# A change to a kernel

A Trainium2 kernel in raw Bass. Each change is traced through the code before it is run; then its result is given, and at the end why.

## The inputs

From the reference program:

~~~python
kernel_name = 'mk_early_fusion_d1_tok_img1024_r4_8daf4b'
~~~

The reference program's inputs, by name, type and shape:

~~~text
x: float32 [32, 3, 96, 96]
txt: float32 [32, 32, 256]
L0_tok_ln1_g: float32 [768]
L0_tok_ln1_b: float32 [768]
L0_tok_W_proj: float32 [768, 256]
L0_tok_b_proj: float32 [256]
L0_tok_ln2_g: float32 [256]
L0_tok_ln2_b: float32 [256]
L0_tok_cls_token: float32 [1, 1, 256]
L0_tok_pos_emb: float32 [1, 37, 256]
L0_attn_q_w: float32 [16, 64, 256]
L0_attn_q_b: float32 [16, 1, 64]
L0_attn_k_w: float32 [16, 64, 256]
L0_attn_k_b: float32 [16, 1, 64]
L0_attn_v_w: float32 [16, 64, 256]
L0_attn_v_b: float32 [16, 1, 64]
L0_attn_l_w: float32 [256, 1024]
L0_attn_l_b: float32 [1, 256]
L0_ffn_w_g: float32 [256, 8]
L0_ffn_c_fc: float32 [8, 256, 1024]
L0_ffn_c_proj: float32 [8, 1024, 256]
~~~

## The kernel

This version passes the check below. Parts that the changes do not touch are left out, as marked.

~~~python
from contextlib import ExitStack
import concourse.bass as bass
from concourse import mybir
F32 = mybir.dt.float32
F32R = mybir.dt.float32r
BF16 = mybir.dt.bfloat16
I32 = mybir.dt.int32
U32 = mybir.dt.uint32
ALU = mybir.AluOpType
ACT = mybir.ActivationFunctionType
AX = mybir.AxisListType.X
BATCH, SEQ, D = 32, 69, 256
NPATCH, NTXT, PD = 36, 32, 768
HEADS, HD = 16, 64
NEXP, FF, TOPK = 8, 1024, 2
# ... lines 16 to 20 left out
KD = D // 128
KP = PD // 128
KF = FF // 128
PAIRS = HEADS // 2
PT = BATCH * NPATCH // 128
PIECE = 3 * HEADS * HD // 6
VALUE_PIECES = (0, 4)
PAIR_PIECES = (1, 2, 3, 5)
A_LN = 3
PBUF = 5
WARM = 4
NOW = 3
BPG = 4
GROUPS = BATCH // BPG
GT = BPG * SEQ
TPG = 3
TR = GT // TPG
TILES = GROUPS * TPG
NQKV = 3 * PAIRS
VCOLS = PIECE
VTILES = 2 * TPG
UNITS = 2 * BPG
BANKS = 5
EARLY = 4
LEAD = 2
RING = 4
EACH = 2 * BPG
ALL = UNITS * GROUPS
ROW = D + 1 + NEXP
# ... lines 50 to 56 left out
PICKS = 11
# ... lines 58 to 86 left out
VALUE_RUNS = [[run for run in runs(0, SEQ) if run[3] == t] for t in range(TPG)]
def pair_columns(u, j):
    at = PAIR_PIECES[u // 2] * PIECE + (2 * (u % 2) + j) * 128
    return slice(at, at + 128)
# ... lines 91 to 97 stand in the diff
    def of(self, f):
        if self.k is None:
            return f(self.i)
        return self.k * (f(self.i + self.span) - f(self.i)) + f(self.i)
# ... lines 102 to 110 left out
def wait(eng, sem, step, f):
    assert step.k is None or f(step.i) >= 0
    if step.k is not None or f(step.i) > 0:
        eng.wait_ge(sem, step.of(f))
def wait_apart(eng, sem, step, f):
    wait(eng, sem, step, f)
    if step.k is not None:
        eng.nop(nofuse=True)
# ... lines 119 to 126 stand in the diff
              ("table", last, 0)]
    return {use: (n % BANKS, n // BANKS + 1) for n, use in enumerate(order)}
# ... lines 129 to 137 stand in the diff
    blocks = [("qkv", m + LEAD, j) for j in range(2)] if m + LEAD < ALL else []
# ... lines 139 to 144 stand in the diff
    if g >= 1 and u == 2:
        uses += [("ytr", g - 1, n) for n in range(2)]
    uses += [("value", n, 0) for n in value_tiles(m)]
    if g >= 1 and u == (7 if g + 1 < GROUPS else 6):
        uses += [("rank", g - 1, 0)]
    if g >= 1 and u in (0, 1):
        uses += [("proj", g - 1, u)]
    if g >= 2 and u == 3:
# ... lines 153 to 160 stand in the diff
    USE = bank_uses()
    x2_dram = nc.dram_tensor("token_rows", (TOKENS, ROW), F32, kind="Internal").ap()
    ctx = ExitStack()
    with ctx:
        def sb(name, shape, dt=F32, stack=ctx):
            return stack.enter_context(nc.sbuf_tensor(name, shape, dt))
        def sem(name):
            return ctx.enter_context(nc.semaphore(name))
        pair = [ctx.enter_context(nc.psum_tensor(f"pair{i}", [128, 2, 512], F32)) for i in range(2)]
        lone = [ctx.enter_context(nc.psum_tensor(f"lone{i}", [128, 512], F32)) for i in range(2)]
        vt_ps = ctx.enter_context(nc.psum_tensor("vt_ps", [128, 512], F32))
        shared = [pair[1][:, 0, :], pair[1][:, 1, :], lone[1], lone[0], vt_ps]
        ct_ps = ctx.enter_context(nc.psum_tensor("ct_ps", [128, 512], F32))
        ident = sb("ident", [128, 128])
        held = sb("held", [128, TILES * D])
        rows = held[0:TR, :].rearrange("p (t d) -> p t d", d=D)
        xg = [held[0:XR, i * XT * ROW:(i + 1) * XT * ROW].rearrange("p (t n) -> p t n", n=ROW) for i in range(2)]
        ids = sb("ids", [TR, TILES, 1], I32)
        parts_of = sb("parts_of", [TR, TILES, PARTS])
# ... lines 180 to 184 left out
        minus1 = sb("minus1", [128, TPG])
# ... lines 186 to 190 left out
        sent = sb("sent", [TR, TPG, ROW])
# ... lines 192 to 198 left out
        e_gap = sb("e_gap", [TR, TPG])
        denom = sb("denom", [TR, TPG])
        prob = sb("prob", [TR, TOPK, TPG])
        part = sb("part", [TR, TOPK, TPG, NEXP])
        chosen = sb("chosen", [TR, TPG, TOPK, NEXP])
# ... lines 204 to 219 left out
        bmem = ctx.enter_context(ExitStack())
# ... lines 221 to 223 left out
        wl_lo = sb("wl_lo", [128, PAIRS, D], F32R, bmem)
        qk_all = sb("qk_all", [128, RING, 2, GT], F32, bmem)
        qkv = [qk_all[:, i, :, :] for i in range(RING)]
        with ExitStack() as rmem:
            raw0 = sb("raw0", [128, PAIRS * D + KP * D + 3 * PD], F32, rmem)
# ... lines 229 to 235 stand in the diff
        bq_sb = sb("bq_sb", [128, 2 * PAIRS], F32, bmem)
        bv_sb = sb("bv_sb", [TR, HEADS * HD], F32, bmem)
        bl_sb = sb("bl_sb", [128, KD], F32, bmem)
        wg_sb = sb("wg_sb", [128, KD, NEXP], F32, bmem)
        wg_mid = sb("wg_mid", [128, KD, NEXP], F32, bmem)
        part_of = sb("part_of", [128, 128], F32, bmem)
        z_stat = sb("z_stat", [128, 6], F32, bmem)
# ... lines 243 to 250 stand in the diff
            pT_lo0 = sb("pT_lo0", [128, KP, 128], F32R, amem)
            a_stat = sb("a_stat", [128, 2, 6], F32, amem)
# ... lines 253 to 261 left out
            spin = sb("spin", [128, D], BF16, amem)
        flat0 = raw0[:, :]
# ... lines 264 to 270 stand in the diff
        wp_raw = flat0[:, at:at + KP * D].rearrange("p (k n) -> p k n", k=KP)
        at += KP * D
# ... lines 273 to 276 left out
        with ExitStack() as smem:
# ... lines 278 to 283 left out
            m_mv = sb("m_mv", [TR, TPG, 2], F32, smem)
            m_rs = sb("m_rs", [TR, TPG], F32, smem)
# ... lines 286 to 305 left out
        s_const, s_wp, s_gain, s_bp, s_small, s_wll, s_pos, s_ident, s_class, s_text = (
            sem(n) for n in ("s_const", "s_wp", "s_gain", "s_bp", "s_small", "s_wll", "s_pos", "s_ident", "s_class", "s_text"))
        s_texts = sem("s_texts")
        s_wql = [sem(f"s_wql{i}") for i in range(6)]
        s_patch = [sem(f"s_patch{i}") for i in range(PBUF)]
        s_rows = [sem(f"s_rows{i}") for i in range(4)]
        s_spin, s_zeros, s_half, s_masks, s_n_rs, s_m_rs = (
            sem(n) for n in ("s_spin", "s_zeros", "s_half", "s_masks", "s_n_rs", "s_m_rs"))
        s_a_ln, s_a_std, s_z_rs, s_turned, s_stat, s_pT, s_pT_hi, s_pT_lo, s_z, s_z1, s_z_ln, s_zmul, s_zrow = (
            sem(n) for n in ("s_a_ln", "s_a_std", "s_z_rs", "s_turned", "s_stat", "s_pT", "s_pT_hi", "s_pT_lo", "s_z", "s_z1", "s_z_ln",
                             "s_zmul", "s_zrow"))
        s_wp_hi, s_wp_lo, s_wq_hi, s_wq_lo, s_wq_lo2, s_wl_hi, s_wl_lo, s_gb, s_cs, s_sums = (
            sem(n) for n in ("s_wp_hi", "s_wp_lo", "s_wq_hi", "s_wq_lo", "s_wq_lo2", "s_wl_hi", "s_wl_lo", "s_gb", "s_cs", "s_sums"))
        s_full = [sem(f"s_full{i}") for i in range(BANKS)]
        s_free = [sem(f"s_free{i}") for i in range(BANKS)]
        s_h, s_n_ln, s_xn, s_xT_hi, s_xT_lo = (sem(n) for n in ("s_h", "s_n_ln", "s_xn", "s_xT_hi", "s_xT_lo"))
# ... lines 322 to 328 stand in the diff
                             "s_prob", "s_ids", "s_sent"))
# ... lines 330 to 336 stand in the diff
        s_xe, s_xe_hi, s_xe_lo, s_mid, s_gelu, s_act_hi, s_act_lo, s_y, s_yrow, s_added = (
            sem(n) for n in ("s_xe", "s_xe_hi", "s_xe_lo", "s_mid", "s_gelu", "s_act_hi", "s_act_lo", "s_y", "s_yrow", "s_added"))
        y_banks = [lone[0], lone[1], pair[0][:, 0, :], pair[0][:, 1, :], lone[0], lone[1]]
# ... lines 340 to 347 left out
        def _(sp):
            def load_patch(i):
                sp.dma_start(patch[i], patches[i]).then_inc(s_patch[i], 16)
            def load_wq(n):
                w = slice(n * PIECE, (n + 1) * PIECE)
                sp.dma_start(wq_raw[:, :, w], w_qkv.rearrange("(k p) n -> p k n", p=128)[:, :, w]).then_inc(s_wql[n], 16)
            def move_rows(i):
                sp.wait_ge(s_zrow, i + 1)
                for n, m, t, r in PATCH_RUNS[i]:
                    sp.dma_start(rows[r:r + m, t, :], z_row[i % 4][n:n + m, :]).then_inc(s_rows[i % 4], 16)
            sp.dma_start(ident[:, :], ident_in).then_inc(s_ident, 16)
# ... lines 359 to 396 left out
            sp.dma_start(parts_of[:, :, :], id_parts).then_inc(s_parts, 16)
            move_rows(PT - 1)
            out_tile = out.rearrange("(t p) d -> p t d", p=TR)
            def store_h(g):
                sp.wait_ge(s_h2, g + 1)
                sp.dma_start(out_tile[:, g * TPG:(g + 1) * TPG, :], h2[:, :, :]).then_inc(s_h2_out, 16)
            def move_values(n):
                g, k = divmod(n, VTILES)
                h, t = divmod(k, TPG)
                if g >= 1 and t == 0:
                    sp.wait_ge(s_val, UNITS * (g - 1) + (h + 1) * UNITS // 2)
                if n == TPG:
                    sp.wait_ge(s_wq_lo, 6)
                    sp.wait_ge(s_wq_lo2, 6)
# ... lines 411 to 425 stand in the diff
                sp.dma_start(raw_pj[:, :, :], c_proj[e].rearrange("o (k p) n -> p (o k) n", p=128)).then_inc(s_pjl, 16)
            bank, n = USE[("qkv", ALL - 1, 1)]
            sp.wait_ge(s_full[bank], n)
# ... lines 429 to 432 left out
            sp.wait_ge(s_ids, GROUPS)
            sp.wait_ge(s_x2, GROUPS)
            sp.dma_start(x2_tile[:, t, 0:D + 1], sent[:, :, 0:D + 1]).then_inc(s_last, 16)
            sp.wait_ge(s_prob, 6 * (GROUPS - 1) + 3)
            sp.dma_start(x2_tile[:, t, D + 1:], sent[:, :, D + 1:]).then_inc(s_last, 16)
            store_h(GROUPS - 1)
            def stage_d(st):
                if st.i + 1 < NEXP:
                    nxt = st.of(lambda i: i + 1)
                    if st.i == 0 and st.k is None:
                        sp.wait_ge(s_xg[0][1], 16 * XT // 2)
                    wait_apart(sp, s_fc_lo, st, lambda i: 4 * (i + 1))
                    load_fc(bass.ds(nxt, 1))
                    wait_apart(sp, s_pj_lo, st, lambda i: 4 * (i + 1))
# ... lines 447 to 451 left out
        def _(pool):
# ... lines 453 to 480 left out
            def root(rs, st, ready, f, done):
                wait(pool, ready, st, f)
                pool.tensor_tensor(rs, rs, half[0:rs.shape[0], 0:rs.shape[1]], ALU.pow).then_inc(done, 1)
# ... lines 484 to 498 left out
            def low_wq(n):
                w = slice(n * PIECE, (n + 1) * PIECE)
                pool.wait_ge(s_wq_hi, n + 1)
                pool.tensor_tensor(wq_lo[:, 0, w], wq_raw[:, 0, w], f32(wq_hi[:, 0, w]), ALU.subtract).then_inc(s_wq_lo, 1)
# ... lines 503 to 505 left out
            def root_in(st, shift):
                root(n_rs[:, :], st, s_n_ln, lambda i: 3 * (i + shift + 1), s_n_rs)
# ... lines 508 to 537 left out
            def root_mid(st, shift):
                if st.i + shift >= 1:
                    wait_apart(pool, s_sent, st, lambda i: 16 * (i + shift))
                root(m_rs[:, :], st, s_m_ln, lambda i: 3 * (i + shift + 1), s_m_rs)
                g = st.of(lambda i: i + shift)
                t = slice(g * TPG, (g + 1) * TPG) if st.k is None else bass.ds(g * TPG, TPG)
                pool.tensor_copy(sent[:, :, D:D + 1].bitcast(I32), ids[:, t, :]).then_inc(s_ids, 1)
            def widen(st, shift):
                wait(pool, s_pick, st, lambda i: PICKS * (i + shift + 1))
                pool.tensor_tensor(gap[:, :], best[:, 1, :], best[:, 0, :], ALU.subtract).then_inc(s_gap, 1)
            def weigh_values(m):
# ... lines 549 to 555 stand in the diff
                    pool.wait_ge(s_ctx, m - 1)
                v = value_rows[h][:, :, :, n * 128:(n + 1) * 128]
                for k in range(2):
                    done = pool.tensor_tensor(
# ... lines 560 to 564 left out
            def weigh(st, shift):
                def before(n):
                    wait(pool, s_prob, st, lambda i: 6 * (i + shift) + n)
                wait(pool, s_egap, st, lambda i: i + shift + 1)
                pool.tensor_tensor(denom[:, :], e_gap[:, :], minus1[0:TR, :], ALU.subtract).then_inc(s_prob, 1)
                before(1)
                pool.tensor_tensor(prob[:, 0, :], denom[:, :], minus1[0:TR, :], ALU.pow).then_inc(s_prob, 1)
                before(2)
                pool.tensor_tensor(prob[:, 1, :], prob[:, 0, :], e_gap[:, :], ALU.mult).then_inc(s_prob, 1)
                before(3)
                for k in range(TOPK):
                    pool.tensor_tensor(part[:, k, :, :], chosen[:, :, k, :],
                                       prob[:, k, :].unsqueeze(2).broadcast_to([TR, TPG, NEXP]), ALU.mult).then_inc(s_prob, 1)
                before(5)
                pool.tensor_tensor(sent[:, :, D + 1:], part[:, 0, :, :], part[:, 1, :, :], ALU.add).then_inc(s_prob, 1)
            def store_x2(st, shift):
                wait(pool, s_prob, st, lambda i: 6 * (i + shift + 1))
                wait(pool, s_ids, st, lambda i: i + shift + 1)
                wait_apart(pool, s_x2, st, lambda i: i + shift + 1)
                g = st.of(lambda i: i + shift)
                pool.dma_start(x2_tile[:, bass.ds(g * TPG, TPG), :], sent[:, :, :]).then_inc(s_sent, 16)
            def spread(st, shift):
                def before(n):
                    wait(pool, s_spread, st, lambda i: SPREAD * (i + shift) + n)
# ... lines 589 to 600 left out
                if st.i + shift >= 1:
                    bank, nth = use("table", st, shift - 1, 0)
                    wait(pool, s_free[bank], st, nth)
                pool.tensor_tensor(in_spot[:, :, :, :],
                                   chosen[:, :, :, :].rearrange("p t k e -> p (t k) e").unsqueeze(3)
# ... lines 606 to 635 stand in the diff
                weigh_values(UNITS * g + 1)
                weigh_values(UNITS * g + 2)
                if before:
                    root_mid(st, -1)
# ... lines 640 to 644 left out
                if g == 0:
                    pool.wait_ge(s_masks, 13)
# ... lines 647 to 652 stand in the diff
                if more:
                    weigh_values(UNITS * g + 7)
                if before:
# ... lines 656 to 660 left out
            pool.wait_ge(s_h2, GROUPS - 3)
            for i in range(2):
# ... lines 663 to 669 stand in the diff
                p = (st.i + shift) % 2
                if st.k is not None or st.i + shift > 0:
                    pool.memset(xg[p][:, :, D:D + 1].bitcast(I32), FAR).then_inc(s_blank, 1)
# ... lines 673 to 680 left out
            pool.wait_ge(s_sent, 16 * (GROUPS - 1))
            pool.wait_ge(s_last, 32)
# ... lines 683 to 697 left out
        def _(act):
# ... lines 699 to 710 left out
            def scale_rows(i):
                z = z_row[i % 4][:, :]
                act.wait_ge(s_z1, i + 1)
                act.wait_ge(s_z_rs, i + 1)
                act.activation(z, z, ACT.Copy, scale=z_rs[i % 2][:, 0:1]).then_inc(s_zmul, 1)
# ... lines 716 to 723 left out
            def put_qkv(m, j):
# ... lines 725 to 727 left out
                act.activation(qkv[m % RING][:, j, :], shared[bank][:, 0:GT], ACT.Identity,
                               bias=bq_sb[:, c:c + 1]).then_inc(s_free[bank], 1)
# ... lines 730 to 742 left out
            def put_y(st, shift, blocks=range(KD)):
                for c in blocks:
                    bank, nth = use("proj", st, shift, c)
                    wait(act, s_full[bank], st, nth)
                    act.activation(yT[:, c, :], shared[bank][:, 0:GT], ACT.Identity,
                                   bias=bl_sb[:, c:c + 1]).then_inc(s_free[bank], 1)
# ... lines 749 to 761 left out
            for i in range(PT):
# ... lines 763 to 775 left out
                if i == 5:
                    act.dma_start(bq_sb[:, :], b_qkv).then_inc(s_const, 16)
                    act.dma_start(bv_sb[:, :], b_v.broadcast_to([TR, HEADS * HD])).then_inc(s_const, 16)
# ... lines 779 to 782 left out
                if i >= PT - 2:
                    act.wait_ge(s_wll, 16)
                    w = slice((i - PT + 2) * 4, (i - PT + 3) * 4)
                    act.activation(wl_hi[:, w, :], wl_raw[:, w, :], ACT.Copy).then_inc(s_wl_hi, 1)
            act.wait_ge(s_const, 64)
            for m in range(LEAD):
                for j in range(2):
                    put_qkv(m, j)
                if m == 0:
                    scale_rows(PT - 1)
            put_exp(Step(-1), UNITS - 1)
            def take_rows():
                act.wait_ge(s_m_ln, 3 * (GROUPS - 1) + 1)
                for n, (a, b) in enumerate(((0, 1), (1, TPG))):
                    bank, nth = USE[("ytr", GROUPS - 1, n)]
                    copied = act.activation(h2[:, a:b, :], shared[bank][0:TR, 0:(b - a) * D].rearrange("p (t d) -> p t d", d=D),
                                            ACT.Copy).then_inc(s_free[bank], 1)
                bank, nth = USE[("ytr", GROUPS - 1, 0)]
                act.wait_ge(s_free[bank], nth)
                bank, nth = USE[("ytr", GROUPS - 1, 1)]
                act.wait_ge(s_free[bank], nth)
                act.sem_inc(s_h2, 1)
            def unit(m):
                g, u = divmod(m, UNITS)
                if m >= 1:
# ... lines 808 to 814 stand in the diff
                if m + LEAD < ALL:
                    put_qkv(m + LEAD, 0)
                    put_qkv(m + LEAD, 1)
# ... lines 818 to 822 left out
                unit(m)
# ... lines 824 to 830 stand in the diff
                w = slice(q * FF // 4, (q + 1) * FF // 4)
# ... lines 832 to 846 left out
            def put_first(h):
                a, b = HALVES[h]
                for c in range(KD):
                    act.wait_ge(s_xe, KD * h + c + 1)
                    act.activation(xe_hi[:, c, a:b], (vt_ps, ct_ps)[c][:, 0:b - a], ACT.Copy).then_inc(s_xe_hi, 1)
# ... lines 852 to 881 left out
        def _(dve):
# ... lines 883 to 921 left out
            def norm_in(st, shift):
                src = rows_of(st, shift)
                wait(dve, s_h, st, lambda i: i + shift + 1)
                for t in range(TPG):
                    stats = dve.bn_stats(n_stat[:, t, :], src[t])
                stats.then_inc(s_n_ln, 1)
                wait_apart(dve, s_n_ln, st, lambda i: 3 * (i + shift) + 1)
                for t in range(TPG):
                    stats = dve.bn_aggr(n_mv[:, t, :], n_stat[:, t, :])
                stats.then_inc(s_n_ln, 1)
                wait(dve, s_n_ln, st, lambda i: 3 * (i + shift) + 2)
                dve.tensor_scalar(n_rs[:, :], n_mv[:, :, 1], EPS, None, ALU.add).then_inc(s_n_ln, 1)
# ... lines 934 to 944 left out
            def low_xT(st, shift):
                for c in range(KD):
                    bank, nth = use("xt", st, shift, c)
                    wait(dve, s_xT_hi, st, lambda i: KD * (i + shift) + c + 1)
                    dve.tensor_tensor(xT_lo[(st.i + shift) % 2][:, c, :], shared[bank][:, 0:GT],
                                      f32(xT_hi[(st.i + shift) % 2][:, c, :]), ALU.subtract)\
                        .then_inc(s_xT_lo, 1)
                    dve.wait_ge(s_xT_lo, st.of(lambda i: KD * (i + shift) + c + 1))
                    dve.sem_inc(s_free[bank], 1)
# ... lines 954 to 963 left out
            def sum_exp(st, u):
                wait(dve, s_exp, st, lambda i: UNITS * i + u + 1)
                dve.tensor_reduce(zsum[:, :], expo[u % 2][:, :, :], AX, ALU.add).then_inc(s_zs, 1)
                wait(dve, s_zs, st, lambda i: UNITS * i + u + 1)
                wait(dve, s_val, st, lambda i: UNITS * i + u - 1)
# ... lines 969 to 975 stand in the diff
                dve.wait_ge(s_val, ALL - 1)
                v = value_rows[1][:, :, :, 3 * 128:]
                for k in range(2):
                    done = dve.tensor_tensor(
                        vals[u % 2][:, 4 * k:4 * k + 4, :].rearrange("s (b e) d -> s b e d", e=2),
                        v[:, k, :, :].rearrange("s b (e d) -> s b e d", e=2),
                        zinv[u % 2][:, :].rearrange("s (e k b) -> s k b e", e=2, k=2)[:, k, :, :].unsqueeze(3)
                        .broadcast_to([SEQ, 2, 2, HD]), ALU.mult)
# ... lines 984 to 995 stand in the diff
                dve.tensor_tensor(ctx_lo[st.i % 2][:, u, :], ct_ps[:, 0:GT], f32(ctx_hi[st.i % 2][:, u, :]), ALU.subtract).then_inc(s_c_lo, 1)
            def middle_gates():
                bank, nth = USE[("mean", 0, 0)]
                dve.wait_ge(s_full[bank], nth)
                dve.tensor_tensor(wg_mid[:, :, :], wg_sb[:, :, :],
                                  shared[bank][:, 0:NEXP].unsqueeze(1).broadcast_to([128, KD, NEXP]), ALU.subtract)\
                    .then_inc(s_free[bank], 1)
            def norm_last():
                last = GROUPS - 1
# ... lines 1005 to 1010 left out
                stats.then_inc(s_m_ln, 1)
                dve.wait_ge(s_m_ln, 3 * last + 1)
                for t in range(TPG):
                    stats = dve.bn_aggr(m_mv[:, t, :], m_stat[:, t, :])
                stats.then_inc(s_m_ln, 1)
# ... lines 1016 to 1021 stand in the diff
                g = st.of(lambda i: i + shift)
                parts = ((0, 1), (1, TPG))
                for n, (a, b) in enumerate(parts):
# ... lines 1025 to 1027 left out
                    dve.tensor_tensor(h2[:, a:b, :], shared[bank][0:TR, 0:(b - a) * D].rearrange("p (t d) -> p t d", d=D),
                                      src, ALU.add).then_inc(s_free[bank], 1)
            def norm_mid(st, shift):
                for n in range(2):
                    bank, nth = use("ytr", st, shift, n)
                    wait(dve, s_free[bank], st, nth)
                dve.sem_inc(s_h2, 1)
                for t in range(TPG):
                    stats = dve.bn_stats(m_stat[:, t, :], h2[:, t, :])
                stats.then_inc(s_m_ln, 1)
                wait_apart(dve, s_m_ln, st, lambda i: 3 * (i + shift) + 1)
                for t in range(TPG):
                    stats = dve.bn_aggr(m_mv[:, t, :], m_stat[:, t, :])
                stats.then_inc(s_m_ln, 1)
                wait(dve, s_m_ln, st, lambda i: 3 * (i + shift) + 2)
                dve.tensor_scalar(m_rs[:, :], m_mv[:, :, 1], EPS, None, ALU.add).then_inc(s_m_ln, 1)
            def norm_mid_end(st, shift):
                wait(dve, s_m_rs, st, lambda i: i + shift + 1)
                wait(dve, s_h2, st, lambda i: i + shift + 1)
                for t in range(TPG):
                    done = dve.tensor_scalar(sent[:, t, 0:D], h2[:, t, :], m_mv[:, t, 0:1], m_rs[:, t:t + 1],
                                             ALU.subtract, ALU.mult)
                done.then_inc(s_x2, 1)
# ... lines 1051 to 1057 left out
            def pick(st, shift, k):
# ... lines 1059 to 1063 left out
                def before(n):
                    wait(dve, s_pick, st, lambda i: PICKS * (i + shift) + n)
# ... lines 1066 to 1099 left out
            def put_place(st, shift):
                every_choice = [TR, TPG * TOPK, XT + 1]
                def before(n):
                    wait(dve, s_place, st, lambda i: PLACED * (i + shift) + n)
# ... lines 1104 to 1113 left out
            def put_row(st, shift):
                bank, nth = use("rank", st, shift, 0)
                def before(n):
                    wait(dve, s_place, st, lambda i: PLACED * (i + shift) + n)
# ... lines 1118 to 1131 left out
            def low_wq(n):
                w = slice(n * PIECE, (n + 1) * PIECE)
                dve.wait_ge(s_wq_hi, n + 1)
                dve.tensor_tensor(wq_lo[:, 1, w], wq_raw[:, 1, w], f32(wq_hi[:, 1, w]), ALU.subtract).then_inc(s_wq_lo2, 1)
# ... lines 1136 to 1138 left out
            dve.tensor_scalar(gain_bias[:, :, 0], g1_sb[:, :], -1.0, None, ALU.mult).then_inc(s_gb, 1)
            dve.tensor_copy(gain_bias[:, :, 1], b1_sb[:, :]).then_inc(s_gb, 1)
            for k in range(KP):
                dve.wait_ge(s_wp_hi, k + 1)
                dve.scalar_tensor_tensor(wp_lo[:, k, :], wp_raw[:, k, :], g1_sb[:, k:k + 1], f32(wp_hi[:, k, :]),
                                         ALU.mult, ALU.subtract).then_inc(s_wp_lo, 1)
# ... lines 1145 to 1147 left out
            dve.tensor_tensor(sums[:, :], lone[1][0:2, 0:D], bp_sb[:, :], ALU.add).then_inc(s_sums, 1)
            for i in range(PT):
# ... lines 1150 to 1159 left out
                if i == PT - 1:
                    low_xT(Step(0), 0)
# ... lines 1162 to 1170 stand in the diff
                more, before = g + 1 < GROUPS, g >= 1
                if m == 0:
                    dve.wait_ge(s_masks, 13)
                if u == 2 and g == 0:
                    middle_gates()
                if u == 0 and g >= 2:
# ... lines 1177 to 1184 stand in the diff
                if m >= 1:
# ... lines 1186 to 1205 stand in the diff
                    residual(st, -1)
# ... lines 1207 to 1221 stand in the diff
                    take_counts(st, -1)
                    put_place(st, -1)
# ... lines 1224 to 1226 left out
            last = Step(GROUPS)
            low_ctx(Step(GROUPS - 1), UNITS - 1)
            add_table(last, -2)
            norm_last()
# ... lines 1231 to 1237 stand in the diff
            put_row(last, -1)
            wide = [XR, NEXP, XT]
            dve.tensor_tensor(second[:, :, :], place_of[:, :, :], carry[:, 0:NEXP].unsqueeze(2).broadcast_to(wide), ALU.is_ge)\
# ... lines 1241 to 1243 left out
            dve.wait_ge(s_free[bank], nth)
# ... lines 1245 to 1247 left out
            dve.tensor_tensor(second[:, :, :], second[:, :, :], token[:, NEXP:, :], ALU.mult).then_inc(s_found, 1)
# ... lines 1249 to 1295 left out
            def stage_d(st):
# ... lines 1297 to 1316 left out
                more = st.i + 1 < NEXP
# ... lines 1318 to 1334 left out
        def _(pe):
# ... lines 1336 to 1366 left out
            def project(i):
# ... lines 1368 to 1378 left out
                pe.matmul(lone[p][:, 0:D], stat_row[p][:, :], sums[:, :], start=False, stop=True).then_inc(s_z, 1)
            def free(st, kind, shift, c):
                bank, nth = use(kind, st, shift, c)
                wait(pe, s_free[bank], st, lambda i: nth(i) - 1)
                return bank
            def taken(st, kind, shift, blocks):
                for bank in range(BANKS):
                    mine = [c for c in blocks if USE[(kind, st.i + shift, c)][0] == bank]
                    if mine:
                        wait(pe, s_free[bank], st, lambda i: USE[(kind, i + shift, mine[-1])][1])
            def turn_x(st, shift, blocks=range(KD)):
                wait(pe, s_xn, st, lambda i: i + shift + 1)
                for c in blocks:
                    bank = free(st, "xt", shift, c)
                    for t in range(TPG):
                        done = pe.transpose(shared[bank][:, t * TR:(t + 1) * TR], xn[:, t, c * 128:(c + 1) * 128],
                                            ident[0:TR, 0:TR])
                    done.then_inc(s_full[bank], 1)
            def project_qkv(m, j):
                g, u = divmod(m, UNITS)
                if u == 0 and j == 0:
                    pe.wait_ge(s_xT_lo, KD * (g + 1))
                if g == 0 and j == 0:
                    ready = PAIR_PIECES[u // 2] + 1
                    pe.wait_ge(s_wq_lo, ready)
                    pe.wait_ge(s_wq_lo2, ready)
                if m == 0 and j < 2:
                    pe.wait_ge(s_z1, PT - 1 + j)
                bank, nth = USE[("qkv", m, j)]
                if nth > 1:
                    pe.wait_ge(s_free[bank], nth - 1)
                w = pair_columns(u, j)
                x_hi, x_lo = xT_hi[g % 2], xT_lo[g % 2]
                three(shared[bank][:, 0:GT], [(wq_hi[:, k, w], wq_lo[:, k, w], x_hi[:, k, :], x_lo[:, k, :])
                                              for k in range(KD)]).then_inc(s_full[bank], 1)
            def projected(m, blocks):
                for j in blocks:
                    bank, nth = USE[("qkv", m, j)]
                    pe.wait_ge(s_free[bank], nth)
            def project_values(n):
                g, k = divmod(n, VTILES)
                h, t = divmod(k, TPG)
                bank, nth = USE[("value", n, 0)]
                if nth > 1:
                    pe.wait_ge(s_free[bank], nth - 1)
                if k == 0:
                    pe.wait_ge(s_xT_lo, KD * (g + 1))
                if g == 0 and t == 0:
                    pe.wait_ge(s_wq_lo, VALUE_PIECES[h] + 1)
                    pe.wait_ge(s_wq_lo2, VALUE_PIECES[h] + 1)
                r, w = slice(t * TR, (t + 1) * TR), value_columns(h)
                x_hi, x_lo = xT_hi[g % 2], xT_lo[g % 2]
                three(shared[bank][0:TR, 0:VCOLS], [(x_hi[:, k, r], x_lo[:, k, r], wq_hi[:, k, w], wq_lo[:, k, w])
                                                    for k in range(KD)]).then_inc(s_full[bank], 1)
# ... lines 1433 to 1541 left out
            for i in range(PT):
# ... lines 1543 to 1546 left out
                if i == PT - 1:
                    turn_x(Step(0), 0)
# ... lines 1549 to 1560 stand in the diff
                g, u = divmod(m, UNITS)
                st = Step(g)
                more, before, blocks = g + 1 < GROUPS, g >= 1, m + LEAD < ALL
# ... lines 1564 to 1566 left out
                    score(m + 1)
                if u == 4 and before:
# ... lines 1569 to 1574 stand in the diff
                    project_last(range(3, 6))
                if blocks:
                    project_qkv(m + LEAD, 0)
                    project_qkv(m + LEAD, 1)
# ... lines 1579 to 1584 left out
                if u in (0, 1) and before:
                    project_out(g - 1, u)
                if u == 3 and g >= 2:
# ... lines 1588 to 1595 stand in the diff
            context(Step(GROUPS - 1), UNITS - 1)
            project_last(range(UNITS - 2, UNITS - 1))
# ... lines 1598 to 1635 left out
            def expand(f, h):
                a, b = HALVES[h]
                w = slice(f * 128, (f + 1) * 128)
                return three(pair[f % 2][:, h, 0:b - a],
                             [(fc_hi[:, k, w], fc_lo[:, k, w], xe_hi[:, k, a:b], xe_lo[:, k, a:b]) for k in range(KD)])
            def expand_first(f):
                if f >= 2:
                    pe.wait_ge(s_half_gelu, f - 1)
                expand(f, 0).then_inc(s_half_mid, 1)
            pe.wait_ge(s_free[4], max(nth for bank, nth in USE.values() if bank == 4))
            turn_first(0)
            pe.wait_ge(s_fc_hi, 4)
            for _ in range(8):
                pe.matmul(pair[0][:, 0, 0:D], fc_hi[:, 0, 0:128], fc_hi[:, 0, 0:D], start=True, stop=True)
            pe.wait_ge(s_xe_lo, KD)
# ... lines 1651 to 1724 left out
~~~

## The check

Each version is built for the chip and then run in the instruction-level simulator with its race detector on. The run must end, and the outputs must be finite and agree with the reference within bounds. A version can fail by a data race, a semaphore race, a deadlock, NaN or inf, wrong values, a read of memory that it has not written, or a refusal by the build. The simulator fills memory that was never written with NaN and refuses most reads of bytes that still belong to an earlier tile.

## Change 1, to the kernel above

~~~diff
--- before.py
+++ after.py
@@ -91,7 +91,7 @@
 def value_columns(h):
     return slice(VALUE_PIECES[h] * PIECE, (VALUE_PIECES[h] + 1) * PIECE)
 def landed(n, p):
-    return 16 * sum(len(VALUE_RUNS[i % TPG]) for i in range(p, n, 2))
+    return 16 * sum(len(VALUE_RUNS[i % TPG]) for i in range(p, n, TPG))
 class Step:
     def __init__(self, i, k=None, span=1):
         self.i, self.k, self.span = i, k, span
@@ -119,8 +119,7 @@
 def bank_uses():
     last = GROUPS - 1
     order = [("xt", 0, c) for c in range(KD)]
-    for m in range(LEAD):
-        order += [("qkv", m, 0), ("qkv", m, 1), ("value", m, 0)]
+    order += [("value", n, 0) for n in range(TPG)] + [("qkv", m, j) for m in range(LEAD) for j in range(2)]
     for m in range(ALL):
         order += unit_uses(m)
     order += [("table", last - 1, 0), ("ytr", last, 0), ("ytr", last, 1), ("logit", last, 0), ("rank", last, 0),
@@ -129,9 +128,9 @@
 def value_tiles(m):
     g, u = divmod(m, UNITS)
     n = VTILES * g
-    tiles = {1: [n + 3], 2: [n + 4, n + 5], 5: [n + 6], 6: [n + 7, n + 8]}.get(u, [])
-    if m == 0:
-        tiles = [2]
+    tiles = {0: [n + 5], 3: [n + 6], 4: [n + 7], 5: [n + 8], 6: [n + 9], 7: [n + 10]}.get(u, [])
+    if m < TPG:
+        tiles = [TPG + m]
     return [i for i in tiles if i < VTILES * GROUPS]
 def unit_uses(m):
     g, u = divmod(m, UNITS)
@@ -139,6 +138,8 @@
     uses = []
     if g >= 1:
         uses += {4: [("x2t", g - 1, c) for c in range(KD)], 5: [("logit", g - 1, 0)]}.get(u, [])
+    if g + 1 < GROUPS and u == 2:
+        uses += [("xt", g + 1, c) for c in range(KD)]
     if m == ALL - 2:
         uses += [("proj", g, c) for c in range(KD)]
     uses += blocks
@@ -153,8 +154,6 @@
         uses += [("table", g - 2, 0)]
     if g == 0 and u == 1:
         uses += [("mean", 0, 0)]
-    if g + 1 < GROUPS and u == 4:
-        uses += [("xt", g + 1, c) for c in range(KD)]
     return uses
 def program(nc, patches, txt, ln1_g, ln1_b, w_proj, b_proj, ln2_g, ln2_b, cls, pos,
             w_qkv, b_qkv, b_v, w_l, b_l, w_g, c_fc, c_proj, ident_in, id_parts, out):
@@ -229,7 +228,8 @@
         ctx1 = [sb(f"ctx1_{i}", [128, PAIRS, GT], F32R, bmem) for i in range(2)]
         h2 = sb("h2", [128, TPG, D], F32, bmem)[0:TR, :, :]
         yT = sb("yT", [128, KD, GT], F32, bmem)
-        sb("rest_of_raw0", [128, 152], F32, bmem)
+        fall = sb("fall", [TR, TPG], F32, bmem)
+        sb("rest_of_raw0", [128, 144], F32, bmem)
         raw1 = sb("raw1", [128, KD * NQKV * 128], F32, bmem)
         ctx0 = [sb(f"ctx0_{i}", [128, PAIRS, GT], F32R, bmem) for i in range(2)]
         ctx_hi, ctx_lo = [ctx0[0], ctx1[0]], [ctx0[1], ctx1[1]]
@@ -243,8 +243,8 @@
         z_mv = [sb(f"z_mv{i}", [128, 2], F32, bmem) for i in range(2)]
         z_rs = [sb(f"z_rs{i}", [128, 1], F32, bmem) for i in range(2)]
         z_row = [sb(f"z_row{i}", [128, D], F32, bmem) for i in range(4)]
-        g2_sb = sb("g2_sb", [128, D], F32, bmem)
-        b2_sb = sb("b2_sb", [128, D], F32, bmem)
+        gain_shift = sb("gain_shift", [128, 2 * D], F32, bmem)
+        g2_sb, b2_sb = gain_shift[:, 0:D], gain_shift[:, D:]
         bp_sb = sb("bp_sb", [2, D], F32, bmem)
         with ExitStack() as amem:
             pT_hi0 = sb("pT_hi0", [128, KP, 128], F32R, amem)
@@ -264,7 +264,7 @@
         qk_flat = qk_all[:, :, :, :].rearrange("p r c n -> p (r c n)")
         wq_raw = raw1[:, :].rearrange("p (k n) -> p k n", k=KD)
         value_rows = [wq_raw[0:SEQ, :, at:at + 2 * VCOLS].rearrange("s k (b n) -> s k b n", b=2) for at in (0, 4 * PIECE)]
-        value_tile = [wq_raw[0:TR, p, 2 * PIECE:2 * PIECE + VCOLS] for p in range(2)]
+        value_tile = [wq_raw[0:TR, p, 2 * PIECE:2 * PIECE + VCOLS] for p in range(2)] + [gain_shift[0:TR, :]]
         x2T = wq_raw[:, :, 3 * PIECE:3 * PIECE + GT]
         wl_raw = flat0[:, 0:PAIRS * D].rearrange("p (k n) -> p k n", k=PAIRS)
         at = PAIRS * D
@@ -322,7 +322,7 @@
         s_score, s_top, s_sub, s_exp, s_zs, s_zi, s_val, s_ctx, s_c_hi, s_c_lo = (
             sem(n) for n in ("s_score", "s_top", "s_sub", "s_exp", "s_zs", "s_zi", "s_val", "s_ctx", "s_c_hi", "s_c_lo"))
         s_begun = sem("s_begun")
-        s_moved = [sem(f"s_moved{i}") for i in range(2)]
+        s_moved = [sem(f"s_moved{i}") for i in range(TPG)]
         s_h2, s_h2_out, s_m_ln, s_x2 = (sem(n) for n in ("s_h2", "s_h2_out", "s_m_ln", "s_x2"))
         s_pick, s_place, s_found, s_found_ix, s_chosen, s_rank, s_gap, s_egap, s_prob, s_ids, s_sent = (
             sem(n) for n in ("s_pick", "s_place", "s_found", "s_found_ix", "s_chosen", "s_rank", "s_gap", "s_egap",
@@ -330,7 +330,8 @@
         s_reach, s_in_row, s_spread, s_blank, s_parts = (
             sem(n) for n in ("s_reach", "s_in_row", "s_spread", "s_blank", "s_parts"))
         s_half_mid, s_half_gelu, s_half_hi, s_half_lo = (sem(n) for n in ("s_half_mid", "s_half_gelu", "s_half_hi", "s_half_lo"))
-        s_part_of, s_wg_mid, s_last, s_denom, s_share = (sem(n) for n in ("s_part_of", "s_wg_mid", "s_last", "s_denom", "s_share"))
+        s_part_of, s_wg_mid, s_last, s_denom, s_share, s_fall = (
+            sem(n) for n in ("s_part_of", "s_wg_mid", "s_last", "s_denom", "s_share", "s_fall"))
         s_fcl, s_pjl, s_fc_hi, s_fc_lo, s_pj_hi, s_pj_lo = (
             sem(n) for n in ("s_fcl", "s_pjl", "s_fc_hi", "s_fc_lo", "s_pj_hi", "s_pj_lo"))
         s_xg = [[sem(f"s_xg{i}_{h}") for h in range(2)] for i in range(2)]
@@ -411,15 +412,18 @@
                 bank, nth = USE[("value", n, 0)]
                 sp.wait_ge(s_free[bank], nth)
                 for b, n0, r, _, m in VALUE_RUNS[t]:
-                    sp.dma_start(value_rows[h][n0:n0 + m, b // 2, b % 2, :], value_tile[n % 2][r:r + m, :])\
-                        .then_inc(s_moved[n % 2], 16)
+                    sp.dma_start(value_rows[h][n0:n0 + m, b // 2, b % 2, :], value_tile[t][r:r + m, :])\
+                        .then_inc(s_moved[t], 16)
             for n in range(TPG):
                 move_values(n)
             for g in range(GROUPS):
+                for n in range(VTILES * g + TPG, VTILES * (g + 1)):
+                    move_values(n)
                 if g >= 1:
                     store_h(g - 1)
-                for n in range(VTILES * g + TPG, min(VTILES * (g + 1) + TPG, VTILES * GROUPS)):
-                    move_values(n)
+                if g + 1 < GROUPS:
+                    for n in range(VTILES * (g + 1), VTILES * (g + 1) + TPG):
+                        move_values(n)
             def load_fc(e):
                 sp.dma_start(raw_fc[:, :, :], c_fc[e].rearrange("o (k p) n -> p (o k) n", p=128)).then_inc(s_fcl, 16)
             def load_pj(e):
@@ -549,7 +553,7 @@
                 g, u = divmod(m, UNITS)
                 h, n = divmod(u, UNITS // 2)
                 if n == 0:
-                    for p in range(2):
+                    for p in range(TPG):
                         pool.wait_ge(s_moved[p], landed(VTILES * g + (h + 1) * TPG, p))
                 pool.wait_ge(s_zi, m + 1)
                 if m >= 2:
@@ -606,30 +610,38 @@
                                    .broadcast_to([TR, TPG * TOPK, NEXP, PARTS * XT]),
                                    tile_id[:, :, :, :].rearrange("p c n s -> p c (n s)").unsqueeze(2)
                                    .broadcast_to([TR, TPG * TOPK, NEXP, PARTS * XT]), ALU.mult).then_inc(s_spread, 1)
+            def root_last():
+                last = GROUPS - 1
+                pool.wait_ge(s_m_ln, 3 * last + 2)
+                pool.tensor_tensor(fall[:, :], m_mv[:, :, 0], minus1[0:TR, :], ALU.mult).then_inc(s_fall, 1)
+                pool.wait_ge(s_sent, 16 * last)
+                root(m_rs[:, :], Step(GROUPS), s_m_ln, lambda i: 3 * i, s_m_rs)
+                pool.wait_ge(s_fall, 1)
+                pool.wait_ge(s_m_rs, GROUPS)
+                pool.tensor_tensor(fall[:, :], fall[:, :], m_rs[:, :], ALU.mult).then_inc(s_fall, 1)
+                pool.tensor_copy(sent[:, :, D:D + 1].bitcast(I32), ids[:, last * TPG:TILES, :]).then_inc(s_ids, 1)
             def weigh_last():
-                def before(n):
-                    pool.wait_ge(s_prob, 6 * (GROUPS - 1) + n)
-                pool.wait_ge(s_pick, PICKS * GROUPS)
+                last = GROUPS - 1
+                pool.wait_ge(s_pick, PICKS * last + 7)
                 pool.tensor_tensor(gap[:, :], best[:, 1, :], best[:, 0, :], ALU.subtract).then_inc(s_share, 1)
                 pool.wait_ge(s_share, 1)
                 pool.tensor_tensor(gap[:, :], gap[:, :], m_rs[:, :], ALU.mult).then_inc(s_gap, 1)
+                pool.wait_ge(s_pick, PICKS * GROUPS)
                 pool.wait_ge(s_egap, GROUPS)
-                pool.tensor_tensor(denom[:, :], e_gap[:, :], minus1[0:TR, :], ALU.subtract).then_inc(s_denom, 1)
+                pool.tensor_tensor(part[:, 1, :, :], chosen[:, :, 1, :],
+                                   e_gap[:, :].unsqueeze(2).broadcast_to([TR, TPG, NEXP]), ALU.mult).then_inc(s_prob, 1)
+                pool.wait_ge(s_prob, 6 * last + 1)
+                pool.tensor_tensor(part[:, 0, :, :], part[:, 1, :, :], chosen[:, :, 0, :], ALU.add).then_inc(s_prob, 1)
+                pool.wait_ge(s_prob, 6 * last + 2)
                 pool.wait_ge(s_denom, 2)
-                pool.tensor_tensor(prob[:, 1, :], prob[:, 0, :], e_gap[:, :], ALU.mult).then_inc(s_share, 1)
-                pool.wait_ge(s_share, 2)
-                for k in range(TOPK):
-                    pool.tensor_tensor(part[:, k, :, :], chosen[:, :, k, :],
-                                       prob[:, k, :].unsqueeze(2).broadcast_to([TR, TPG, NEXP]), ALU.mult).then_inc(s_prob, 1)
-                before(2)
-                pool.tensor_tensor(sent[:, :, D + 1:], part[:, 0, :, :], part[:, 1, :, :], ALU.add).then_inc(s_prob, 1)
+                pool.tensor_tensor(sent[:, :, D + 1:], part[:, 0, :, :],
+                                   prob[:, 0, :].unsqueeze(2).broadcast_to([TR, TPG, NEXP]), ALU.mult).then_inc(s_prob, 1)
             def stage_b(g):
                 st = Step(g)
                 more, before = g + 1 < GROUPS, g >= 1
                 weigh_values(UNITS * g)
-                if more:
+                if g == 0:
                     root_in(st, 1)
-                if g == 0:
                     low_wq(5)
                 if g >= 2:
                     spread(st, -2)
@@ -647,6 +659,8 @@
                     pool.wait_ge(s_parts, 16)
                 weigh_values(UNITS * g + 4)
                 weigh_values(UNITS * g + 5)
+                if g + 2 < GROUPS:
+                    root_in(st, 2)
                 weigh_values(UNITS * g + 6)
                 if before:
                     widen(st, -1)
@@ -663,7 +677,7 @@
                 pool.memset(xg[i][:, :, :], 0.0).then_inc(s_zeros, 1)
             pool.wait_ge(s_zeros, 3)
             pool.memset(xg[0][:, :, D:D + 1].bitcast(I32), FAR).then_inc(s_blank, 1)
-            root_mid(Step(GROUPS), -1)
+            root_last()
             weigh_last()
             spread(Step(GROUPS), -1)
             def fetch(st, shift):
@@ -808,7 +822,7 @@
                     put_ctx(Step((m - 1) // UNITS), (m - 1) % UNITS)
                 if g >= 1 and u in (1, 2):
                     put_y(Step(g), -1, range(u - 1, u))
-                if g + 1 < GROUPS and u == 5:
+                if g + 1 < GROUPS and u == 2:
                     put_xT(Step(g), 1)
                 if g >= 1 and u == 4:
                     put_x2T(Step(g), -1)
@@ -824,7 +838,14 @@
             put_ctx(Step(GROUPS - 1), UNITS - 1)
             put_y(Step(GROUPS), -1)
             take_rows()
+            def scale_last(t):
+                return act.activation(sent[:, t, 0:D], h2[:, t, :], ACT.Identity, bias=fall[:, t:t + 1], scale=m_rs[:, t:t + 1])
+            act.wait_ge(s_h2, GROUPS)
+            act.wait_ge(s_fall, 2)
+            scale_last(0)
+            scale_last(1)
             put_gap(Step(GROUPS), -1)
+            scale_last(2).then_inc(s_x2, 1)
             def split_fc(st, shift, q):
                 wait(act, s_fcl, st, lambda i: 16 * (i + shift + 1))
                 wait(act, s_mid, st, lambda i: KF * (i + shift))
@@ -969,7 +990,7 @@
                 dve.reciprocal(zinv[u % 2][:, :], zsum[:, :]).then_inc(s_zi, 1)
             def weigh_last_values():
                 u = UNITS - 1
-                for p in range(2):
+                for p in range(TPG):
                     dve.wait_ge(s_moved[p], landed(VTILES * GROUPS, p))
                 dve.wait_ge(s_zi, ALL)
                 dve.wait_ge(s_ctx, ALL - 2)
@@ -984,12 +1005,12 @@
                 done.then_inc(s_val, 1)
             def put_values(n):
                 g, k = divmod(n, VTILES)
-                h = k // TPG
+                h, t = divmod(k, TPG)
                 bank, nth = USE[("value", n, 0)]
                 dve.wait_ge(s_full[bank], nth)
-                if n >= 2:
-                    dve.wait_ge(s_moved[n % 2], landed(n - 1, n % 2))
-                dve.tensor_tensor(value_tile[n % 2], shared[bank][0:TR, 0:VCOLS], bv_sb[:, h * VCOLS:(h + 1) * VCOLS], ALU.add)\
+                if n >= TPG:
+                    dve.wait_ge(s_moved[t], landed(n - 1, t))
+                dve.tensor_tensor(value_tile[t], shared[bank][0:TR, 0:VCOLS], bv_sb[:, h * VCOLS:(h + 1) * VCOLS], ALU.add)\
                     .then_inc(s_free[bank], 1)
             def low_ctx(st, u):
                 wait(dve, s_c_hi, st, lambda i: UNITS * i + u + 1)
@@ -1016,6 +1037,8 @@
                 dve.wait_ge(s_m_ln, 3 * last + 2)
                 dve.tensor_scalar(m_rs[:, :], m_mv[:, :, 1], EPS, None, ALU.add).then_inc(s_m_ln, 1)
             def share_last():
+                dve.wait_ge(s_egap, GROUPS)
+                dve.tensor_scalar(denom[:, :], e_gap[:, :], 1.0, None, ALU.add).then_inc(s_denom, 1)
                 dve.wait_ge(s_denom, 1)
                 dve.reciprocal(prob[:, 0, :], denom[:, :]).then_inc(s_denom, 1)
             def residual(st, shift):
@@ -1162,9 +1185,9 @@
                 norm_z(i)
             dve.wait_ge(s_const, 64)
             dve.wait_ge(s_wq_lo, 3)
-            put_values(0)
+            for n in range(TPG):
+                put_values(n)
             take_max(Step(0), 0)
-            put_values(1)
             def unit(m):
                 g, u = divmod(m, UNITS)
                 st = Step(g)
@@ -1177,8 +1200,6 @@
                     take_counts(st, -2)
                 if u == 4 and g >= 2:
                     add_table(st, -2)
-                if u == 5 and more:
-                    low_xT(st, 1)
                 sum_exp(st, u)
                 if m == ALL - 1:
                     weigh_last_values()
@@ -1186,20 +1207,24 @@
                     low_ctx(Step((m - 1) // UNITS), (m - 1) % UNITS)
                 if m + 1 < ALL:
                     take_max(Step((m + 1) // UNITS), (m + 1) % UNITS)
-                n = VTILES * g
-                for i in {2: [3], 3: [5], 6: [6], 7: [8]}.get(u, []):
-                    if n + i < VTILES * GROUPS:
-                        put_values(n + i)
+                if m >= 1:
+                    for n in value_tiles(m - 1):
+                        put_values(n)
+                if u == 2 and more:
+                    low_xT(st, 1)
                 if u == 0 and g >= 2:
                     put_place(st, -2)
                 if u == 1 and g >= 2:
                     put_row(st, -2)
-                if u == 0 and more:
+                if m == 0:
                     norm_in(st, 1)
                 if u == 1 and more:
                     norm_in_end(st, 1)
-                if m + NOW < 6:
-                    low_wq(m + NOW)
+                if m == 0:
+                    low_wq(NOW)
+                if m == 1:
+                    low_wq(NOW + 1)
+                    low_wq(NOW + 2)
                 if u in (3, 5) and g == 0:
                     low_wl(u // 2 - 1)
                 if u == 2 and before:
@@ -1207,15 +1232,11 @@
                     norm_mid(st, -1)
                 if u == 3 and before:
                     norm_mid_end(st, -1)
-                if m == 0:
-                    put_values(2)
-                if u == 2:
-                    put_values(n + 4)
+                if u == 5 and g + 2 < GROUPS:
+                    norm_in(st, 2)
                 if u == 5 and before:
                     put_logits(st, -1)
                     pick(st, -1, 0)
-                if u == 6 and more:
-                    put_values(n + 7)
                 if u == (6 if more else 5) and before:
                     pick(st, -1, 1)
                 if u == 7 and before and not more:
@@ -1231,7 +1252,6 @@
             put_logits(last, -1)
             pick(last, -1, 0)
             pick(last, -1, 1)
-            norm_mid_end(last, -1)
             share_last()
             take_counts(last, -1)
             put_place(last, -1)
@@ -1549,12 +1569,13 @@
                 project(i)
                 if 1 <= i <= NOW:
                     warm(WARM)
+            for n in range(TPG):
+                project_values(n)
             for m in range(LEAD):
                 if m:
                     score(0)
                 for j in range(2):
                     project_qkv(m, j)
-                project_values(m)
             pe.wait_ge(s_const, 64)
             pe.wait_ge(s_masks, 5)
             def unit(m):
@@ -1569,6 +1590,8 @@
                     turn_x2(st, -1)
                 if u == 5 and before:
                     logit(st, -1, "x2t", x2T, wg_sb)
+                if u == 2 and more:
+                    turn_x(st, 1)
                 if m == ALL - 2:
                     project_last(range(3))
                 if m == ALL - 1:
@@ -1588,8 +1611,6 @@
                     tabulate(st, -2)
                 if u == 1 and g == 0:
                     average_gates()
-                if u == 4 and more:
-                    turn_x(st, 1)
             for m in range(ALL):
                 unit(m)
             last = Step(GROUPS)
~~~

### Trace

1. The hunks in order.
- `landed`: stride 2 becomes TPG=3.
- `bank_uses`: the prologue order becomes xt×2, value 0..2, then qkv(0,0),(0,1),(1,0),(1,1).
- `value_tiles`, `unit_uses`: new tile schedule; xt moves from u=4 to u=2.
- Allocations: `fall` is cut out of `rest_of_raw0`; `g2_sb` and `b2_sb` become halves of `gain_shift`; `gain_shift[0:TR]` is also `value_tile[2]`.
- Semaphores: three `s_moved`, and `s_fall`.
- SP: value moves are indexed by t and reordered around `store_h`.
- Pool: `weigh_values` waits on three semaphores; `root_last` is new; `weigh_last` is rewritten; `root_in` is moved.
- ACT: `put_xT` at u=2, `scale_last`.
- DVE: `weigh_last_values`, `put_values` by t, `share_last`, three prologue puts, norm/low_wq/low_xT moved, last `norm_mid_end` dropped.
- PE: three `project_values` before the qkv prologue; `turn_x` at u=2.

2. Does `landed` count correctly? `range(p, n, 3)` takes the tiles with t=p. `put_values(3)` waits `landed(2, 0)`, which is tile 0. `put_values(12)` waits `landed(11, 0)` = tiles 0,3,6,9. `put_values(47)` waits `landed(46, 2)`, up to tile 44. Each is exactly the set issued on that semaphore before the tile is refilled, so no early engine completions of a later DMA can fill the count. Closed.

3. Is every value tile used once? m=0,1,2 give 3,4,5; m=3..7 give 6,7,8,9,10; m=8 (n=6,u=0) gives 11; m=11 gives 12. In the last group n=42: m=56 gives 47, m=59 gives 48, which is filtered. DVE puts `value_tiles(m - 1)` at m≥1, so tile 47 is put at unit 57. Complete.

4. Can the SP order lock? At g=1 SP moves 9,10,11, waits `s_h2` ≥ 1 in `store_h(0)`, then moves 12..14. Tile 9 waits `s_val` ≥ 8, from Pool's `weigh_values(7)`. DVE needs tile 9 moved only at `put_values(12)` in unit 12, and `s_h2` rises in unit 10. At g=7, tiles 45..47 go, then `store_h(6)`. No cycle appears.

5. Banks in the prologue. The index modulo 5 gives: xt0→0, xt1→1, value0→2, value1→3, value2→4, qkv(0,0)→0 second use, qkv(0,1)→1, qkv(1,0)→2, qkv(1,1)→3. Previously qkv(0,0) was bank 2 and qkv(0,1) bank 3. `shared` makes bank 2 `lone[1]` and bank 3 `lone[0]`.

6. Who used `lone[0]` and `lone[1]` before? `project(i)` ends with `pe.matmul(lone[p][:, 0:D], stat_row[p]...)`, two banks for PT=9 tiles. The last patch tiles 7 and 8 thus stand in the two lone banks. The guard on their reuse is in `project_qkv`: `if m == 0 and j < 2: pe.wait_ge(s_z1, PT - 1 + j)`, that is 8 for the first lone bank and 9 for the second. It fitted qkv(0,0) on `lone[1]` and qkv(0,1) on `lone[0]`.

7. Does the new first user carry that guard? `project_values(n)` waits `s_free[bank]` only if nth > 1; for values 0, 1, 2 nth is 1. For k=0 it waits `s_xT_lo` ≥ 2, `s_wq_lo` ≥ 1 and `s_wq_lo2` ≥ 1. `project_values(1)` waits nothing at all. The `s_z1` waits now stand behind all three, in front of banks 0 and 1.

8. Could `s_xT_lo` ≥ 2 imply that tile 8 has been read? DVE at i = PT-1 runs `low_xT(Step(0), 0)` first and then `norm_z(i)`. The xT increments therefore precede `norm_z(8)` in DVE's queue. The body of `norm_z` is left out, but `scale_rows` needs `s_z1` and `s_z_rs` to normalise `z_row`, so the layer norm of z, with its read of the projected tile, belongs there. `s_wq_lo2` ≥ 1 concerns piece 0 only. PE issues `project(8)` into `lone[0]`, then value 0 into `lone[1]`, then value 1 into `lone[0]`, as fast as it can. Nothing holds value 1 until DVE has read `lone[0]`. The Trainium skill's page on PSUM says a TensorE write beside a VectorE access of one bank and quadrant is a collision, and must be guarded by a semaphore. This is an unordered overwrite of a live PSUM tile.

9. `value_tile[2]` = `gain_shift[0:92, :]`. Are gain and shift finished with when `put_values(2)` writes it? That put waits `s_full[4]` only, because n=2 is below TPG. Yet ACT calls `scale_rows(PT - 1)` after `put_qkv(0, 0)` and `put_qkv(0, 1)`, whose matmuls PE issues after `project_values(2)`. The use of `g2_sb` and `b2_sb` on the last patch tile is in left-out lines. If it follows the scaling, as the counter chain `s_zmul`, `s_zrow` suggests, the gain is overwritten before tile 8 takes it. No wait on `s_zrow` stands in `put_values`. A second fault of the same kind, resting on unseen lines.

10. Group norms. `norm_in(st, 2)` at u=5 rewrites `n_rs` after `norm_in_end(g+1)` at u=1 on the same engine; Pool's `root_in(st, 2)` waits `s_n_ln` ≥ 3(g+3), and the next `norm_in_end` is in the following group. Counts agree: Step 0 with shift 1, then shift 2 for g=0..5 covers groups 2..7. The producer of `s_h` is left out.

11. The last group. `root_last`: `fall` = -mean, then times `m_rs` after `s_fall` ≥ 1 and `s_m_rs` ≥ 8. `scale_last` gives h2·rs - mean·rs, which equals the former subtract-multiply. ACT's waits on `s_fall` ≥ 2 cover both. `share_last` forms e+1 and its reciprocal; sent = (e·chosen1 + chosen0)·prob0, algebraically the old form. `s_prob` ends at 6·7+3, matching SP's wait. `s_x2` is incremented once by the third scale; ACT is a strict FIFO.

12. Space: 152 floats become 144 plus `fall` of 3 floats, and `gain_shift` equals the two old tensors. Growth is nil.

13. Ranking. The reuse of `lone[0]` by `project_values(1)` without `s_z1` ≥ 9 comes first; it is unordered on every schedule by the printed waits. The overwrite of `gain_shift` follows. Both are accesses that nothing orders, so the forecast is a data race.

Verdict before the run: it fails with a data race (chance of passing: 7 in 100).

### Result

The version failed with a data race.

~~~text
PsumBankConflict: PSUM bank conflict (core 0): DVE READ(lone0) and the earlier PE WRITE(lone0) both use PSUM bank 4, partitions 0-31, and nothing orders them: the earlier instruction is PE instruction #298 and engine DVE is only synchronized with PE instructions through #286.
Prior Instruction I-5144 :  PE Matmult out=[dt.float32@lone0_set:[[512, 92], [1, 512]]] in=[dt.float32r@wq_hi_set+3072:[[6144, 128], [1, 512]], dt.float32r@xT_lo0_set+368:[[552, 128], [1, 92]]] start_tensor_calc=False stop_tensor_calc=True tile_size=(128, 128) tile_position=(0, 0)  update:S[s_full3]++1
Current Instruction I-2619 : DVE BNStats wait:S[s_z]>=9 out=[dt.float32@z_stat_set:[[6, 128], [1, 6]]] in=[dt.float32@lone0_set:[[512, 128], [1, 256]]]  update:S[s_z_ln]++1
~~~

## Trying a fix

Step 8 found this: matmul #298 is value 1 writing `lone[0]`, bank 4, while `norm_z(8)`, `s_z`>=9, still reads it. Values 0 and 1 get the `s_z1` counts 8 and 9 in `project_values`. Step 9's overwrite needs `s_zrow`; `low_wq(NOW + 1)` must precede `put_values(3)`.

~~~diff
--- before.py
+++ after.py
@@ -1187,4 +1187,6 @@
             dve.wait_ge(s_wq_lo, 3)
             for n in range(TPG):
+                if n == TPG - 1:
+                    dve.wait_ge(s_zrow, PT)
                 put_values(n)
             take_max(Step(0), 0)
@@ -1223,6 +1225,6 @@
                 if m == 0:
                     low_wq(NOW)
+                    low_wq(NOW + 1)
                 if m == 1:
-                    low_wq(NOW + 1)
                     low_wq(NOW + 2)
                 if u in (3, 5) and g == 0:
@@ -1442,4 +1444,6 @@
                 if nth > 1:
                     pe.wait_ge(s_free[bank], nth - 1)
+                if n < 2:
+                    pe.wait_ge(s_z1, PT - 1 + n)
                 if k == 0:
                     pe.wait_ge(s_xT_lo, KD * (g + 1))
~~~

Both lone banks are now read before values 0 and 1 enter them. The `s_zrow` wait stands before tile 2 replaces gain and shift; SP already needs that count before moving any value, so a cycle is unlikely. Value 3 needs `s_wq_lo2` >= 5, which unit 0 now supplies instead of the later part of unit 1. A left-out order on PE could still close a cycle through a value bank. Chance of passing: 66 in 100.

The patched version passed the check.

The run confirms that the patched version passes the check; it was not run on a chip. The patch cures the fault. In the message the write of value 1 is the earlier access and the BNStats read the later one, so the try's "still reads it" is not what the run reported; what it reported is that nothing orders the two. The patch holds values 0 and 1 until `s_z1` reaches 8 and 9, and DVE now waits for `s_zrow` before value 2. The old `s_z1` guard in `project_qkv` stays and is now redundant. The `s_zrow` wait rests on left-out gain lines, and no run tested it or the `low_wq` hunk alone.

## Why change 1 failed

The deciding rule is in the message and the Trainium skill's PSUM page: accesses of two engines to one bank and quadrant need a semaphore. Before the change, `pe.wait_ge(s_z1, PT - 1 + j)` gave that order, because qkv(0,0) and qkv(0,1) were the first uses of the lone banks. On a chip (not run) the read could collide or take value data, so harm is possible.

The trace in hindsight. The forecast was right, by the real cause: steps 5 to 8 followed `lone[0]` to `project_values(1)` and found the `s_z1` wait behind it. Step 8 inferred the read of the tile from the left-out `norm_z`; the BNStats in the message settles that. Step 9, the overwrite of `gain_shift` by `put_values(2)`, rested on left-out lines; no run shows it, and the patched version guards it with `s_zrow`. Step 10 left the producer of `s_h` open. The trace did not compare `put_values(3)` in unit 1 with `low_wq(NOW + 1)` after it, although `project_values(3)` waits `s_wq_lo2` >= 5. If, as the old calls suggest, the left-out lines before the units split only pieces 0 to 2, this is a cycle: PE waits in `project_values(3)` for the increment that DVE makes late in unit 1, and before that increment, and before `put_values(3)`, DVE waits in `low_ctx` for unit 0's `context`, which PE issues only after `project_values(3)`. The patched version moves that call to unit 0, and no run shows a deadlock there.

To carry over. When a change reorders the uses of a rotating PSUM bank list, recompute which use is first on each bank that earlier work held, and check that the wait for that work's last read stands before that use.
